# A change to a kernel

A Trainium2 kernel in Tile. Each change is traced through the code before it is run; then its result is given, and at the end why.

## The inputs

The reference program's inputs, by name, type and shape:

~~~text
L0_attn_x: float32 [2, 4096, 256]
L0_attn_time_mix_k: float32 [256]
L0_attn_time_mix_v: float32 [256]
L0_attn_time_mix_r: float32 [256]
L0_attn_W_k: float32 [256, 256]
L0_attn_W_v: float32 [256, 256]
L0_attn_W_r: float32 [256, 256]
L0_attn_W_o: float32 [256, 256]
L0_attn_time_decay: float32 [256]
L0_attn_time_first: float32 [256]
L0_ffn_w1_w: float32 [1024, 256]
L0_ffn_w1_s: float32 [1024]
L0_ffn_w2_w: float32 [1024, 256]
L0_ffn_w2_s: float32 [1024]
L0_ffn_h1_w: float32 [1024, 1024]
L0_ffn_h1_s: float32 [1024]
L0_ffn_h2_w: float32 [1024, 1024]
L0_ffn_h2_s: float32 [1024]
L0_ffn_w3_w: float32 [256, 1024]
L0_ffn_w3_s: float32 [256]
~~~

## The kernel

This version passes the check below.

~~~python
from contextlib import ExitStack
import concourse.bass as bass
import concourse.tile as tile
from concourse import mybir
from concourse._compat import with_exitstack
F32 = mybir.dt.float32
F32R = mybir.dt.float32r
AF = mybir.ActivationFunctionType
ALU = mybir.AluOpType
P = 128
B, T, D, HID = 2, 4096, 256, 1024
TS = 512
ND = D // P
NH = HID // P
NT = T // TS
PIECE = 512
LN_EPS = 1e-5
NEG_CLAMP = -30.0
WKV_EPS = 1e-9
LOG_ZERO = -3.0e38
MK, MV, MR, DECAY, FIRST, S3 = (ND * n for n in range(6))
S1, S2, SH1, SH2 = (6 * ND + NH * n for n in range(4))
NVEC = 6 * ND + 4 * NH
@with_exitstack
def tile_rwkv_block(
    ctx: ExitStack,
    tc: tile.TileContext,
    x: bass.AP,
    vecs: bass.AP,
    w_attn: bass.AP,
    w1: bass.AP,
    w2: bass.AP,
    h1: bass.AP,
    h2: bass.AP,
    w3: bass.AP,
    out: bass.AP,
):
    nc = tc.nc
    flags = ctx.enter_context(tc.tile_pool(name="flags", bufs=1))
    with ExitStack() as inner:
        inexact = split_block(inner, tc, flags, x, vecs, w_attn, w1, w2, h1, h2, w3, out)
    count = nc.values_load(inexact, min_val=0, max_val=1)
    with tc.If(count > 0):
        with ExitStack() as inner:
            general_block(inner, tc, x, vecs, w_attn, w1, w2, h1, h2, w3, out)
def split_block(ctx, tc, flags, x, vecs, w_attn, w1, w2, h1, h2, w3, out):
    nc = tc.nc
    tensor, vector, scalar = nc.tensor, nc.vector, nc.scalar
    const = ctx.enter_context(tc.tile_pool(name="const", bufs=1))
    xpool = ctx.enter_context(tc.tile_pool(name="x", bufs=3))
    wide = ctx.enter_context(tc.tile_pool(name="wide", bufs=4))
    one = ctx.enter_context(tc.tile_pool(name="one", bufs=1))
    tmp = ctx.enter_context(tc.tile_pool(name="tmp", bufs=3))
    hid = ctx.enter_context(tc.tile_pool(name="hid", bufs=16))
    stream = ctx.enter_context(tc.tile_pool(name="stream", bufs=3))
    dram = ctx.enter_context(tc.tile_pool(name="dram", bufs=1, space=bass.MemoryType.DRAM))
    ps_attn = ctx.enter_context(tc.tile_pool(name="ps_attn", bufs=3, space=bass.MemoryType.PSUM))
    ps_sum = ctx.enter_context(tc.tile_pool(name="ps_sum", bufs=1, space=bass.MemoryType.PSUM))
    ps_ffn = ctx.enter_context(tc.tile_pool(name="ps_ffn", bufs=4, space=bass.MemoryType.PSUM))
    tiles = [(b, n) for b in range(B) for n in range(NT)]
    def hbm(t, b, n):
        return t[b, :, n * TS : (n + 1) * TS].rearrange("(h p) t -> p h t", p=P)
    def parts(i):
        n = 2 if i == 0 else 1
        return [slice(k * TS // n, (k + 1) * TS // n) for k in range(n)]
    def load_x(i):
        x_sb = xpool.tile([P, ND, TS], F32, tag="x", name="x_sb")
        queues = {0: (nc.sync, nc.scalar), 1: (nc.scalar,)}.get(i, (nc.gpsimd,))
        for p, queue in zip(parts(i), queues):
            queue.dma_start(out=x_sb[:, :, p], in_=hbm(x, *tiles[i])[:, :, p])
        return x_sb
    loaded = {i: load_x(i) for i in range(2)}
    vec = const.tile([P, NVEC], F32, name="vec")
    nc.sync.dma_start(out=vec, in_=vecs)
    wa_sb = const.tile([P, 4, ND, D], F32, name="wa_sb")
    nc.sync.dma_start(out=wa_sb, in_=w_attn)
    w1_sb = const.tile([P, ND, HID], F32R, name="w1_sb")
    w2_sb = const.tile([P, ND, HID], F32R, name="w2_sb")
    h1_sb = const.tile([P, NH, HID], F32R, name="h1_sb")
    w3_sb = const.tile([P, NH, D], F32R, name="w3_sb")
    h2_hbm = dram.tile([NH, P, NH, P], F32R, name="h2_hbm")
    for sb, src in ((w1_sb, w1), (w2_sb, w2), (h1_sb, h1)):
        nc.gpsimd.dma_start(out=sb, in_=src)
    for f in range(NH):
        nc.gpsimd.dma_start(out=h2_hbm[f], in_=h2[:, :, f * P : (f + 1) * P])
    nc.gpsimd.dma_start(out=w3_sb, in_=w3)
    eps = const.tile([P, 1], F32, name="eps")
    vector.memset(eps, LN_EPS)
    root = const.tile([P, 1], F32, name="root")
    def load_sqrt_table():
        return scalar.activation(root, eps, AF.Sqrt)
    load_sqrt_table()
    mean_w = const.tile([P, P], F32, name="mean_w")
    vector.memset(mean_w, 1.0 / D)
    mean_wr = const.tile([P, P], F32R, name="mean_wr")
    scalar.activation(mean_wr, mean_w, AF.Copy)
    unmix = const.tile([P, 3 * ND], F32, name="unmix")
    vector.tensor_scalar(unmix, vec[:, 0 : 3 * ND], -1.0, 1.0, ALU.mult, ALU.add)
    prev = const.tile([P, ND, 1], F32, name="prev")
    log_max = const.tile([P, ND], F32, name="log_max")
    numer = const.tile([P, ND], F32, name="numer")
    pieces = []
    for sb, src in ((w1_sb, w1), (w2_sb, w2), (h1_sb, h1), (w3_sb, w3)):
        n = src.shape[1] * src.shape[2] // PIECE
        sb, src = (t.rearrange("p a b -> p (a b)") for t in (sb, src))
        pieces += [(sb[:, k * PIECE : (k + 1) * PIECE], src[:, k * PIECE : (k + 1) * PIECE]) for k in range(n)]
    rounded = const.tile([P, len(pieces) + NH * (NH * P // PIECE)], F32, name="rounded")
    found = iter(range(rounded.shape[1]))
    def compare(kept, given, shape):
        raw = tmp.tile(shape, F32, tag="full", name="raw")
        nc.gpsimd.dma_start(out=raw, in_=given)
        j = next(found)
        vector.scalar_tensor_tensor(
            raw, raw, 1.0, kept.bitcast(F32), ALU.mult, ALU.not_equal, accum_out=rounded[:, j : j + 1]
        )
    def col(base, j):
        return vec[:, base + j : base + j + 1]
    def product(psum, weights, src):
        n = len(src)
        for c in range(n):
            tensor.matmul(psum, weights(c), src[c], start=c == 0, stop=c == n - 1)
    def split_product(psum, weights, src):
        n = len(src)
        for c in range(n):
            hi, lo = src[c]
            tensor.matmul(psum, weights(c), hi, start=c == 0, stop=False)
            tensor.matmul(psum, weights(c), lo, start=False, stop=c == n - 1)
    def split(hi, lo, full):
        scalar.activation(hi, full, AF.Copy)
        vector.tensor_tensor(lo, full, hi.bitcast(F32), ALU.subtract)
    def average(psum, both, busy):
        if busy:
            pieces = one.tile([P, 2, TS], F32R, tag="sums", name="sums")
            split(pieces[:, 0, :], pieces[:, 1, :], both)
            split_product(psum, lambda c: mean_wr, [(pieces[:, 0, :], pieces[:, 1, :])])
        else:
            tensor.matmul(psum, mean_w, both, start=True, stop=True)
    def column_mean(src, mean, tag, parts, busy):
        both = one.tile([P, TS], F32, tag=tag, name="both")
        for p in parts:
            vector.tensor_tensor(both[:, p], src[:, 0, p], src[:, 1, p], ALU.add)
            average(mean[:, p], both[:, p], busy)
    def layernorm(src, mean, xc, tag, parts, busy):
        for p in parts:
            for h in range(ND):
                vector.tensor_tensor(xc[:, h, p], src[:, h, p], mean[:, p], ALU.subtract)
        yield
        sq = wide.tile([P, ND, TS], F32, tag="wide", name="sq")
        var = ps_sum.tile([P, TS], F32, tag="ps", name="var")
        rstd = one.tile([P, TS], F32, tag=tag, name="rstd")
        for p in parts:
            scalar.activation(sq[:, :, p], xc[:, :, p], AF.Square)
            marks["sq"] = vector.tensor_tensor(sq[:, 0, p], sq[:, 0, p], sq[:, 1, p], ALU.add)
            average(var[:, p], sq[:, 0, p], busy)
        for p in parts:
            scalar.activation(rstd[:, p], var[:, p], AF.Sqrt, bias=eps)
        yield
        for p in parts:
            vector.reciprocal(rstd[:, p], rstd[:, p])
            for h in range(ND):
                vector.tensor_tensor(xc[:, h, p], xc[:, h, p], rstd[:, p], ALU.mult)
        yield
    def wkv(h, k, v, r, y, parts, first):
        w, u = col(DECAY, h), col(FIRST, h)
        lm = one.tile([P, TS + 1], F32, tag="lm", name="lm")
        num = one.tile([P, TS + 1], F32, tag="num", name="num")
        if first:
            vector.memset(lm[:, 0:1], LOG_ZERO)
            vector.memset(num[:, 0:1], 0.0)
        else:
            vector.tensor_copy(lm[:, 0:1], log_max[:, h : h + 1])
            vector.tensor_copy(num[:, 0:1], numer[:, h : h + 1])
        def after(p):
            return slice(p.start + 1, p.stop + 1)
        sc = one.tile([P, 2, TS], F32, tag="sc", name="sc")
        so = one.tile([P, 2, TS], F32, tag="so", name="so")
        for p in parts:
            vector.tensor_tensor_scan(
                lm[:, after(p)], w.to_broadcast([P, p.stop - p.start]), k[:, p], lm[:, p.start : p.start + 1],
                ALU.add, ALU.max,
            )
            vector.scalar_tensor_tensor(sc[:, 1, p], lm[:, p], w, k[:, p], ALU.add, ALU.subtract)
            vector.tensor_scalar(sc[:, 0, p], sc[:, 1, p], NEG_CLAMP, 0.0, ALU.max, ALU.min)
            vector.tensor_scalar(sc[:, 1, p], sc[:, 1, p], 0.0, -NEG_CLAMP, ALU.max, ALU.min)
            scalar.activation(sc[:, 0, p], sc[:, 0, p], AF.Exp)
            scalar.activation(sc[:, 1, p], sc[:, 1, p], AF.Exp, scale=-1.0)
            vector.scalar_tensor_tensor(so[:, 1, p], k[:, p], u, lm[:, p], ALU.add, ALU.subtract)
            vector.tensor_scalar(so[:, 1, p], so[:, 1, p], NEG_CLAMP, -NEG_CLAMP, ALU.max, ALU.min)
        vector.tensor_copy(log_max[:, h : h + 1], lm[:, TS:])
        for p in parts:
            scalar.activation(so[:, 0, p], so[:, 1, p], AF.Sigmoid, scale=-1.0)
            scalar.activation(so[:, 1, p], so[:, 1, p], AF.Sigmoid)
            marks["sigmoid"] = scalar.activation(r[:, p], r[:, p], AF.Sigmoid)
        yield
        for p in parts:
            vector.tensor_tensor(sc[:, 1, p], sc[:, 1, p], v[:, p], ALU.mult)
            vector.tensor_tensor_scan(
                num[:, after(p)], sc[:, 0, p], sc[:, 1, p], num[:, p.start : p.start + 1], ALU.mult, ALU.add
            )
        vector.tensor_copy(numer[:, h : h + 1], num[:, TS:])
        yield
        for p in parts:
            vector.tensor_tensor(so[:, 0, p], so[:, 0, p], num[:, p], ALU.mult)
            vector.tensor_tensor(so[:, 1, p], so[:, 1, p], v[:, p], ALU.mult)
            vector.tensor_tensor(so[:, 0, p], so[:, 0, p], so[:, 1, p], ALU.add)
            vector.tensor_tensor(y[:, h, p], so[:, 0, p], r[:, p], ALU.mult)
        yield
    def normalise(i):
        x_sb = loaded.pop(i)
        if i + 1 < len(tiles) and i > 0:
            loaded[i + 1] = load_x(i + 1)
        pool, tag = (ps_ffn, "pf") if i == 1 else (ps_sum, "ps")
        mean = pool.tile([P, TS], F32, tag=tag, name="mean")
        column_mean(x_sb, mean, "rstd1", parts(i), i > 0)
        if i == 1:
            yield
        xn = one.tile([P, ND, TS + 1], F32, tag="xn", name="xn")
        if tiles[i][1] == 0:
            vector.memset(xn[:, :, 0:1], 0.0)
        else:
            vector.tensor_copy(xn[:, :, 0:1], prev)
        yield from layernorm(x_sb, mean, xn[:, :, 1:], "rstd1", parts(i), i > 0)
        vector.tensor_copy(prev, xn[:, :, TS:])
        normal[i] = (x_sb, xn)
    def attention(i):
        first, ps_of = tiles[i][1] == 0, parts(i)
        x_sb, xn = normal.pop(i)
        mixed = []
        for m in range(3):
            mx = wide.tile([P, ND, TS], F32, tag="wide", name="mx")
            for p in ps_of:
                for h in range(ND):
                    j = m * ND + h
                    if i == 0:
                        scalar.activation(mx[:, h, p], xn[:, h, p], AF.Copy, scale=unmix[:, j : j + 1])
                    else:
                        vector.tensor_scalar(mx[:, h, p], xn[:, h, p], unmix[:, j : j + 1], None, ALU.mult)
                    vector.scalar_tensor_tensor(
                        mx[:, h, p], xn[:, h, p.start + 1 : p.stop + 1], vec[:, j : j + 1], mx[:, h, p],
                        ALU.mult, ALU.add,
                    )
            mixed.append(mx)
            yield
        y = wide.tile([P, ND, TS], F32, tag="wide", name="y")
        for h in range(ND):
            kvr = []
            for m, name in enumerate("kvr"):
                pool, tag = (ps_ffn, "pf") if i == 0 and h and name != "r" else (ps_attn, "pa")
                ps = pool.tile([P, TS], F32, tag=tag, name="ps_" + name)
                for p in ps_of:
                    product(
                        ps[:, p],
                        lambda c, m=m: wa_sb[:, m, c, h * P : (h + 1) * P],
                        [mixed[m][:, c, p] for c in range(ND)],
                    )
                kvr.append(ps)
            yield
            yield from wkv(h, *kvr, y, ps_of, first)
        for h in range(ND):
            ps = ps_attn.tile([P, TS], F32, tag="pa", name="ps_o")
            for p in ps_of:
                product(
                    ps[:, p],
                    lambda c: wa_sb[:, 3, c, h * P : (h + 1) * P],
                    [y[:, c, p] for c in range(ND)],
                )
                vector.tensor_tensor(x_sb[:, h, p], x_sb[:, h, p], ps[:, p], ALU.add)
        yield
        if i == 0:
            with tc.issue_after(marks["sigmoid"].ins):
                load_sqrt_table()
        mean = ps_sum.tile([P, TS], F32, tag="ps", name="mean")
        column_mean(x_sb, mean, "rstd2", ps_of, i > 0)
        x2 = wide.tile([P, ND, TS], F32, tag="wide", name="x2")
        yield from layernorm(x_sb, mean, x2, "rstd2", ps_of, i > 0)
        x2_hi = one.tile([P, ND, TS], F32R, tag="x2_hi", name="x2_hi")
        x2_lo = one.tile([P, ND, TS], F32R, tag="x2_lo", name="x2_lo")
        for p in ps_of:
            split(x2_hi[:, :, p], x2_lo[:, :, p], x2[:, :, p])
        got[i] = (x_sb, [(x2_hi[:, c, :], x2_lo[:, c, :]) for c in range(ND)])
    def hidden():
        return (
            hid.tile([P, TS], F32R, tag="hi", name="hi"),
            hid.tile([P, TS], F32R, tag="lo", name="lo"),
        )
    def ffn(i, x1, x2):
        checks = pieces[2 * (i - 1) : 2 * i] if i > 0 else []
        ha = []
        for f in range(NH):
            fs = slice(f * P, (f + 1) * P)
            pa = ps_ffn.tile([P, TS], F32, tag="pf", name="pa")
            split_product(pa, lambda c: w1_sb[:, c, fs], x2)
            pb = ps_ffn.tile([P, TS], F32, tag="pf", name="pb")
            split_product(pb, lambda c: w2_sb[:, c, fs], x2)
            full = tmp.tile([P, TS], F32, tag="full", name="gated")
            scalar.activation(full, pa, AF.Silu, scale=col(S1, f))
            vector.scalar_tensor_tensor(full, pb, col(S2, f), full, ALU.mult, ALU.mult)
            hi, lo = hidden()
            split(hi, lo, full)
            ha.append((hi, lo))
            yield
        for layer, scales in enumerate((SH1, SH2)):
            src, ha = ha, []
            for f in range(NH):
                fs = slice(f * P, (f + 1) * P)
                if layer == 1:
                    block = stream.tile([P, NH, P], F32R, tag="h2", name="h2_sb")
                    nc.sync.dma_start(out=block.bitcast(F32), in_=h2_hbm[f].bitcast(F32))
                ps = ps_ffn.tile([P, TS], F32, tag="pf", name="ph")
                split_product(ps, lambda c: block[:, c, :] if layer else h1_sb[:, c, fs], src)
                hi, lo = hidden()
                scalar.activation(hi, ps, AF.Gelu, scale=col(scales, f))
                full = tmp.tile([P, TS], F32, tag="full", name="full")
                scalar.activation(full, ps, AF.Gelu, scale=col(scales, f))
                vector.tensor_tensor(lo, full, hi.bitcast(F32), ALU.subtract)
                ha.append((hi, lo))
                if layer == 0 and f % 4 == 0 and checks:
                    compare(*checks.pop(), [P, PIECE])
                if layer == 1 and i == f + 1:
                    n = PIECE // P
                    for c in range(0, NH, n):
                        compare(block[:, c : c + n, :], h2[:, c : c + n, fs], [P, n, P])
                yield
        for h in range(ND):
            ps = ps_ffn.tile([P, TS], F32, tag="pf", name="po")
            split_product(ps, lambda c: w3_sb[:, c, h * P : (h + 1) * P], ha)
            vector.scalar_tensor_tensor(
                x1[:, h, :], ps, col(S3, h), x1[:, h, :], ALU.mult, ALU.add
            )
            yield
        nc.gpsimd.dma_start(out=hbm(out, *tiles[i]), in_=x1)
    def run(steps):
        for _ in steps:
            pass
    normal, got, marks = {}, {}, {}
    here, second = normalise(0), normalise(1)
    for _ in range(2):
        next(here)
    with tc.issue_after(marks["sq"].ins):
        next(second)
    run(here)
    here = attention(0)
    for _ in range(ND + 1 + 4 * ND + 3):
        next(here)
    with tc.issue_after(marks["sq"].ins):
        next(second)
    run(here)
    for i in range(len(tiles)):
        ahead = attention(i + 1) if i + 1 < len(tiles) else iter(())
        further = normalise(i + 2) if i + 2 < len(tiles) else iter(())
        for step, _ in enumerate(ffn(i, *got.pop(i))):
            if step >= NH:
                next(ahead, None)
            if i == 0 and step % 2:
                next(second, None)
            if step > 2 * NH - 2 and step % 2:
                next(further, None)
        run(ahead)
        run(further)
    assert len(pieces) <= 2 * (len(tiles) - 1)
    total = flags.tile([P, 1], F32, name="total")
    vector.tensor_reduce(total, rounded, mybir.AxisListType.X, ALU.add)
    everywhere = ps_attn.tile([P, 1], F32, tag="pa", name="everywhere")
    tensor.matmul(everywhere, mean_w, total, start=True, stop=True)
    inexact = flags.tile([P, 1], mybir.dt.int32, name="inexact")
    vector.tensor_scalar(inexact, everywhere, 0.0, None, ALU.is_gt)
    return inexact[0:1, 0:1]
def general_block(
    ctx: ExitStack,
    tc: tile.TileContext,
    x: bass.AP,
    vecs: bass.AP,
    w_attn: bass.AP,
    w1: bass.AP,
    w2: bass.AP,
    h1: bass.AP,
    h2: bass.AP,
    w3: bass.AP,
    out: bass.AP,
):
    nc = tc.nc
    tensor, vector, scalar = nc.tensor, nc.vector, nc.scalar
    const = ctx.enter_context(tc.tile_pool(name="const", bufs=1))
    xpool = ctx.enter_context(tc.tile_pool(name="x", bufs=2))
    wide = ctx.enter_context(tc.tile_pool(name="wide", bufs=4))
    one = ctx.enter_context(tc.tile_pool(name="one", bufs=1))
    two = ctx.enter_context(tc.tile_pool(name="two", bufs=2))
    hid = ctx.enter_context(tc.tile_pool(name="hid", bufs=2))
    ps_attn = ctx.enter_context(tc.tile_pool(name="ps_attn", bufs=3, space=bass.MemoryType.PSUM))
    ps_ffn = ctx.enter_context(tc.tile_pool(name="ps_ffn", bufs=5, space=bass.MemoryType.PSUM))
    tiles = [(b, n) for b in range(B) for n in range(NT)]
    def hbm(t, b, n):
        return t[b, :, n * TS : (n + 1) * TS].rearrange("(h p) t -> p h t", p=P)
    def load_x(i):
        x_sb = xpool.tile([P, ND, TS], F32, tag="x", name="x_sb")
        nc.sync.dma_start(out=x_sb, in_=hbm(x, *tiles[i]))
        return x_sb
    loaded = {0: load_x(0)}
    vec = const.tile([P, NVEC], F32, name="vec")
    nc.sync.dma_start(out=vec, in_=vecs)
    wa_sb = const.tile([P, 4, ND, D], F32, name="wa_sb")
    nc.sync.dma_start(out=wa_sb, in_=w_attn)
    w1_sb = const.tile([P, ND, HID], F32, name="w1_sb")
    w2_sb = const.tile([P, ND, HID], F32, name="w2_sb")
    h1_sb = const.tile([P, NH, HID], F32, name="h1_sb")
    h2_sb = const.tile([P, NH, HID], F32, name="h2_sb")
    w3_sb = const.tile([P, NH, D], F32, name="w3_sb")
    for sb, src in ((w1_sb, w1), (w2_sb, w2), (h1_sb, h1), (h2_sb, h2), (w3_sb, w3)):
        nc.sync.dma_start(out=sb, in_=src)
    mean_w = const.tile([P, P], F32, name="mean_w")
    vector.memset(mean_w, 1.0 / D)
    eps = const.tile([P, 1], F32, name="eps")
    vector.memset(eps, LN_EPS)
    unmix = const.tile([P, 3 * ND], F32, name="unmix")
    vector.tensor_scalar(unmix, vec[:, 0 : 3 * ND], -1.0, 1.0, ALU.mult, ALU.add)
    prev = const.tile([P, ND, 1], F32, name="prev")
    log_max = const.tile([P, ND], F32, name="log_max")
    numer = const.tile([P, ND], F32, name="numer")
    def col(base, j):
        return vec[:, base + j : base + j + 1]
    def product(psum, weights, src):
        n = len(src)
        for c in range(n):
            tensor.matmul(psum, weights(c), src[c], start=c == 0, stop=c == n - 1)
    def layernorm(src, dst, xc):
        mean = ps_attn.tile([P, TS], F32, tag="pa", name="mean")
        product(mean, lambda c: mean_w, [src[:, h, :] for h in range(ND)])
        for h in range(ND):
            vector.tensor_tensor(xc[:, h, :], src[:, h, :], mean, ALU.subtract)
        yield
        sq = wide.tile([P, ND, TS], F32, tag="wide", name="sq")
        scalar.activation(sq, xc, AF.Square)
        var = ps_attn.tile([P, TS], F32, tag="pa", name="var")
        product(var, lambda c: mean_w, [sq[:, h, :] for h in range(ND)])
        rstd = one.tile([P, TS], F32, tag="rstd", name="rstd")
        scalar.activation(rstd, var, AF.Sqrt, bias=eps)
        yield
        vector.reciprocal(rstd, rstd)
        for h in range(ND):
            vector.tensor_tensor(dst[:, h, :], xc[:, h, :], rstd, ALU.mult)
        yield
    def wkv(h, k, v, r, y, first):
        w, u = col(DECAY, h), col(FIRST, h)
        lm = one.tile([P, TS + 1], F32, tag="lm", name="lm")
        num = one.tile([P, TS + 1], F32, tag="num", name="num")
        if first:
            vector.memset(lm[:, 0:1], LOG_ZERO)
            vector.memset(num[:, 0:1], 0.0)
        else:
            vector.tensor_copy(lm[:, 0:1], log_max[:, h : h + 1])
            vector.tensor_copy(num[:, 0:1], numer[:, h : h + 1])
        vector.tensor_tensor_scan(
            lm[:, 1:], w.to_broadcast([P, TS]), k, lm[:, 0:1], ALU.add, ALU.max
        )
        vector.tensor_copy(log_max[:, h : h + 1], lm[:, TS:])
        old, new = lm[:, :TS], lm[:, 1:]
        sc = two.tile([P, 2, TS], F32, tag="sc", name="sc")
        vector.scalar_tensor_tensor(sc[:, 0, :], old, w, new, ALU.add, ALU.subtract)
        vector.tensor_tensor(sc[:, 1, :], k, new, ALU.subtract)
        vector.tensor_scalar(sc, sc, NEG_CLAMP, None, ALU.max)
        scalar.activation(sc, sc, AF.Exp)
        peak = one.tile([P, TS], F32, tag="peak", name="peak")
        vector.scalar_tensor_tensor(peak, k, u, old, ALU.add, ALU.max)
        so = two.tile([P, 2, TS], F32, tag="sc", name="so")
        vector.tensor_tensor(so[:, 0, :], old, peak, ALU.subtract)
        vector.scalar_tensor_tensor(so[:, 1, :], k, u, peak, ALU.add, ALU.subtract)
        vector.tensor_scalar(so, so, NEG_CLAMP, None, ALU.max)
        scalar.activation(so, so, AF.Exp)
        yield
        vector.tensor_tensor(sc[:, 1, :], sc[:, 1, :], v, ALU.mult)
        vector.tensor_tensor_scan(
            num[:, 1:], sc[:, 0, :], sc[:, 1, :], num[:, 0:1], ALU.mult, ALU.add
        )
        vector.tensor_copy(numer[:, h : h + 1], num[:, TS:])
        den = one.tile([P, TS], F32, tag="den", name="den")
        vector.tensor_tensor(den, so[:, 0, :], so[:, 1, :], ALU.add)
        vector.tensor_scalar(den, den, WKV_EPS, None, ALU.add)
        yield
        vector.reciprocal(den, den)
        vector.tensor_tensor(so[:, 0, :], so[:, 0, :], num[:, :TS], ALU.mult)
        vector.tensor_tensor(so[:, 1, :], so[:, 1, :], v, ALU.mult)
        yield
        vector.tensor_tensor(so[:, 0, :], so[:, 0, :], so[:, 1, :], ALU.add)
        vector.tensor_tensor(so[:, 0, :], so[:, 0, :], den, ALU.mult)
        vector.tensor_tensor(y[:, h, :], so[:, 0, :], r, ALU.mult)
        yield
    def attention(i, got):
        first = tiles[i][1] == 0
        x_sb = loaded.pop(i)
        if i + 1 < len(tiles):
            loaded[i + 1] = load_x(i + 1)
        xn = one.tile([P, ND, TS + 1], F32, tag="xn", name="xn")
        if first:
            vector.memset(xn[:, :, 0:1], 0.0)
        else:
            vector.tensor_copy(xn[:, :, 0:1], prev)
        xc = wide.tile([P, ND, TS], F32, tag="wide", name="xc")
        yield from layernorm(x_sb, xn[:, :, 1:], xc)
        vector.tensor_copy(prev, xn[:, :, TS:])
        mixed = []
        for m in range(3):
            mx = wide.tile([P, ND, TS], F32, tag="wide", name="mx")
            for h in range(ND):
                j = m * ND + h
                part = one.tile([P, TS], F32, tag="part", name="part")
                vector.tensor_scalar(part, xn[:, h, :TS], unmix[:, j : j + 1], None, ALU.mult)
                vector.scalar_tensor_tensor(
                    mx[:, h, :], xn[:, h, 1:], vec[:, j : j + 1], part, ALU.mult, ALU.add
                )
            mixed.append([mx[:, h, :] for h in range(ND)])
            yield
        y = wide.tile([P, ND, TS], F32, tag="wide", name="y")
        for h in range(ND):
            kvr = []
            for m, name in enumerate("kvr"):
                ps = ps_attn.tile([P, TS], F32, tag="pa", name="ps_" + name)
                product(ps, lambda c, m=m: wa_sb[:, m, c, h * P : (h + 1) * P], mixed[m])
                sb = one.tile([P, TS], F32, tag=name, name=name)
                scalar.activation(sb, ps, AF.Sigmoid if name == "r" else AF.Copy)
                kvr.append(sb)
            yield
            yield from wkv(h, *kvr, y, first)
        x1 = two.tile([P, ND, TS], F32, tag="x1", name="x1")
        for h in range(ND):
            ps = ps_attn.tile([P, TS], F32, tag="pa", name="ps_o")
            product(
                ps,
                lambda c: wa_sb[:, 3, c, h * P : (h + 1) * P],
                [y[:, c, :] for c in range(ND)],
            )
            vector.tensor_tensor(x1[:, h, :], x_sb[:, h, :], ps, ALU.add)
        yield
        x2 = one.tile([P, ND, TS], F32, tag="x2", name="x2")
        yield from layernorm(x1, x2, x2)
        got[i] = (x1, x2)
    def ffn(i, x1, x2):
        src = [x2[:, c, :] for c in range(ND)]
        ha = hid.tile([P, NH, TS], F32, tag="hid", name="ha")
        for f in range(NH):
            fs = slice(f * P, (f + 1) * P)
            pa = ps_ffn.tile([P, TS], F32, tag="pf", name="pa")
            product(pa, lambda c: w1_sb[:, c, fs], src)
            pb = ps_ffn.tile([P, TS], F32, tag="pf", name="pb")
            product(pb, lambda c: w2_sb[:, c, fs], src)
            gate = two.tile([P, TS], F32, tag="gate", name="gate")
            scalar.activation(gate, pa, AF.Silu, scale=col(S1, f))
            vector.scalar_tensor_tensor(ha[:, f, :], pb, col(S2, f), gate, ALU.mult, ALU.mult)
            yield
        for weights, scales in ((h1_sb, SH1), (h2_sb, SH2)):
            src = [ha[:, c, :] for c in range(NH)]
            ha = hid.tile([P, NH, TS], F32, tag="hid", name="ha")
            for f in range(NH):
                ps = ps_ffn.tile([P, TS], F32, tag="pf", name="ph")
                product(ps, lambda c: weights[:, c, f * P : (f + 1) * P], src)
                scalar.activation(ha[:, f, :], ps, AF.Gelu, scale=col(scales, f))
                yield
        src = [ha[:, c, :] for c in range(NH)]
        for h in range(ND):
            ps = ps_ffn.tile([P, TS], F32, tag="pf", name="po")
            product(ps, lambda c: w3_sb[:, c, h * P : (h + 1) * P], src)
            vector.scalar_tensor_tensor(
                x1[:, h, :], ps, col(S3, h), x1[:, h, :], ALU.mult, ALU.add
            )
            yield
        nc.sync.dma_start(out=hbm(out, *tiles[i]), in_=x1)
    got = {}
    for _ in attention(0, got):
        pass
    for i in range(len(tiles)):
        ahead = attention(i + 1, got) if i + 1 < len(tiles) else iter(())
        for _ in ffn(i, *got.pop(i)):
            next(ahead, None)
        for _ in ahead:
            pass
def kernel(**inputs):
    import numpy as _np
    import concourse.bacc as _bacc
    import concourse.tile as _tile
    from concourse.bass_utils import run_bass_kernel_spmd as _run
    given = {k: _np.asarray(v) for k, v in inputs.items()}
    def vector(name):
        return given[name].reshape(-1, P).T
    def weights(name):
        w = given[name]
        return w.T.reshape(-1, P, w.shape[0]).transpose(1, 0, 2)
    arrays = {
        "x": given["L0_attn_x"].transpose(0, 2, 1),
        "vecs": _np.concatenate(
            [vector("L0_attn_time_" + n) for n in ("mix_k", "mix_v", "mix_r", "decay", "first")]
            + [vector(f"L0_ffn_{n}_s") for n in ("w3", "w1", "w2", "h1", "h2")],
            axis=1,
        ),
        "w_attn": _np.stack([weights("L0_attn_W_" + n) for n in "kvro"], axis=1),
    }
    for n in ("w1", "w2", "h1", "h2", "w3"):
        arrays[n] = weights(f"L0_ffn_{n}_w")
    arrays = {f"in_{n}": _np.ascontiguousarray(a) for n, a in arrays.items()}
    nc = _bacc.Bacc("TRN2", target_bir_lowering=False, num_devices=1)
    args = [nc.dram_tensor(n, a.shape, F32, kind="ExternalInput").ap() for n, a in arrays.items()]
    args.append(nc.dram_tensor("out", (B, D, T), F32, kind="ExternalOutput").ap())
    with _tile.TileContext(nc) as tc:
        tile_rwkv_block(tc, *args)
    r = _run(nc, [arrays], core_ids=[0])
    return _np.ascontiguousarray(_np.asarray(r.results[0]["out"]).transpose(0, 2, 1))
~~~

## The check

Each version is built for the chip and then run in the instruction-level simulator with its race detector on. The run must end, and the outputs must be finite and agree with the reference within bounds. A version can fail by a data race, a semaphore race, a deadlock, NaN or inf, wrong values, a read of memory that it has not written, or a refusal by the build. The simulator fills memory that was never written with NaN and refuses most reads of bytes that still belong to an earlier tile. Tile gives a tile its slot at its first write; tiles of one tag take their slots in the order in which the code first writes them, while other ready work may be reordered; a deadlock over slots is found when the kernel is built.

## Change 1, to the kernel above

~~~diff
--- before.py
+++ after.py
@@ -127,7 +127,7 @@
             tensor.matmul(psum, weights(c), lo, start=False, stop=c == n - 1)
     def split(hi, lo, full):
         scalar.activation(hi, full, AF.Copy)
-        vector.tensor_tensor(lo, full, hi.bitcast(F32), ALU.subtract)
+        marks["split"] = vector.tensor_tensor(lo, full, hi.bitcast(F32), ALU.subtract)
     def average(psum, both, busy):
         if busy:
             pieces = one.tile([P, 2, TS], F32R, tag="sums", name="sums")
@@ -189,8 +189,8 @@
         vector.tensor_copy(log_max[:, h : h + 1], lm[:, TS:])
         for p in parts:
             scalar.activation(so[:, 0, p], so[:, 1, p], AF.Sigmoid, scale=-1.0)
-            scalar.activation(so[:, 1, p], so[:, 1, p], AF.Sigmoid)
-            marks["sigmoid"] = scalar.activation(r[:, p], r[:, p], AF.Sigmoid)
+            marks["sigmoid"] = scalar.activation(so[:, 1, p], so[:, 1, p], AF.Sigmoid)
+            scalar.activation(r[:, p], r[:, p], AF.Sigmoid)
         yield
         for p in parts:
             vector.tensor_tensor(sc[:, 1, p], sc[:, 1, p], v[:, p], ALU.mult)
@@ -338,13 +338,16 @@
         next(here)
     with tc.issue_after(marks["sq"].ins):
         next(second)
-    run(here)
+    with tc.issue_after(marks["split"].ins):
+        run(here)
     here = attention(0)
-    for _ in range(ND + 1 + 4 * ND + 3):
+    for _ in range(3 + 4 * ND + 3):
         next(here)
     with tc.issue_after(marks["sq"].ins):
         next(second)
     run(here)
+    with tc.issue_after(marks["split"].ins):
+        next(second)
     for i in range(len(tiles)):
         ahead = attention(i + 1) if i + 1 < len(tiles) else iter(())
         further = normalise(i + 2) if i + 2 < len(tiles) else iter(())
~~~

### Trace

1. The diff, hunk by hunk.
 - `split`: the Vector subtract that writes `lo` is now also stored as `marks["split"]`. No buffer changes.
 - `wkv`: `marks["sigmoid"]` now names the Scalar activation on `so[:, 1, p]` instead of the one on `r[:, p]`. The operands and code order stay.
 - Prologue, first part: `run(here)` of `normalise(0)` now stands inside `tc.issue_after(marks["split"].ins)`. It touches Vector instructions on `rstd` (pool `one`, tag `rstd1`), `xn` and `prev`.
 - Prologue, count: `ND + 1 + 4 * ND + 3` becomes `3 + 4 * ND + 3`.
 - Prologue, last part: one extra `next(second)` under `issue_after(marks["split"].ins)`, after `attention(0)` has been run out.

2. Does `marks["split"]` exist at its first use? `normalise(0)` passes `busy` as `i > 0`, which is False, so its `average` takes the plain matmul and never calls `split`. The two `next(here)` steps therefore leave no such key. Next comes `next(second)`, the first step of `normalise(1)`: `column_mean(x_sb, mean, "rstd1", parts(i), i > 0)` with `busy` True. `parts(1)` has one slice, so `average` runs once and calls `split(pieces[:, 0, :], pieces[:, 1, :], both)`. After that `if i == 1: yield` stops the step. The key is set, with no KeyError. It names a Vector subtract of tile 1 that reads `both` and `hi`.

3. Where does `normalise(0)` stand when `run(here)` begins? For i = 0 the `if i == 1` yield is skipped. The first `next` ends at the yield after the `xc` subtractions. The second ends after `scalar.activation(rstd[:, p], var[:, p], AF.Sqrt, bias=eps)` for two parts. What is left for `run(here)` is, on Vector, `vector.reciprocal(rstd[:, p], rstd[:, p])`, the multiplications `xc[:, h, p], xc[:, h, p], rstd[:, p]`, and `vector.tensor_copy(prev, xn[:, :, TS:])`. For two parts that is 2 reciprocals, 4 multiplications and 1 copy. All are on the engine of the marked subtract, so each gets an edge that puts it behind that subtract.

4. Which slots do the two sides share? Pool `one` has `bufs=1`. Under tag `rstd1` the code first writes, in order:
 - `both` of tile 0, from `column_mean(x_sb, mean, "rstd1", ...)`;
 - `rstd` of tile 0, from `rstd = one.tile([P, TS], F32, tag=tag, name="rstd")` with `tag` equal to `"rstd1"`;
 - `both` of tile 1, in the first step of `second`.
 These three share a single slot. `both` of tile 1 is first written by `vector.tensor_tensor(both[:, p], src[:, 0, p], src[:, 1, p], ALU.add)`, and it can be placed only once `rstd` of tile 0 is released. A release depends on all accessors of the tile.

5. Does anything after the marked point still access `rstd` of tile 0? Yes: the 2 reciprocals and 4 multiplications of step 3. They are traced after `both` of tile 1, but they belong to the earlier tile, so the release waits for them. Before the change nothing tied them to tile 1. They needed only the Sqrt results and could be scheduled ahead of the blocked add, after which the slot was free.

6. With the change the dependences are these:
 - the reciprocal of `rstd` (tile 0) waits for the marked subtract, by the new edge;
 - the marked subtract reads `full`, which is `both` of tile 1, and `hi`, which `scalar.activation(hi, full, AF.Copy)` produces from the same `both`;
 - `both` of tile 1 waits for the single `rstd1` slot;
 - the slot waits for the release of `rstd` of tile 0, hence for the multiplications, which read what the reciprocal wrote.
 This is a closed ring.

7. Can the ring be broken by another slot or another order? A second buffer would break it, but `one` is made with `bufs=1`. A different tag would too, but `normalise` passes `"rstd1"` to both `column_mean` and `layernorm`; `"rstd2"` belongs to `attention`. If `both` of tile 1 were placed before `rstd` of tile 0, the order would differ, but tiles of one tag are first written in code order and the Sqrt write is traced first. The edge being NoSync does not help: it still orders the scheduling of the later instruction behind the earlier one, and all of these stand in one Vector order. The ring holds on every schedule.

8. Could the marked subtract be one that does not need the blocked slot? Between step 2 and the new `with`, no other call to `split` occurs, since `average` for tile 0 is not busy and `attention(0)` has not begun. The argument `marks["split"].ins` is evaluated on entry, so it is tile 1's subtract. The finding stands.

9. Remaining places, briefly. The count: with ND = 2 both forms give 14. `attention` yields 3 times for mixing, 4 per head for 8, once after the output projection, then inside `layernorm`; 14 stops after the Sqrt of the second normalisation. The change is neutral here.

10. The sigmoid mark: it now names the `so[:, 1, p]` activation of the last part and head, traced before the `r` activation. `load_sqrt_table` is held only behind the former. It writes `root` from `eps`, and no result uses `root`. The Trainium skill's page on ScalarE's activation LUTs says a compiler pass puts a table load before each activation that needs one, so the two may swap at a cost in time and not in value. This closes.

11. The last `next(second)`: here `marks["split"]` is the final `x2_lo` subtract of `attention(0)`, since `run(here)` ended with those splits. `normalise(1)` then traces its Square, variance and Sqrt. The Vector work in that step, including the `sq` add, waits for `x2_lo`, which depends on `x2` of tile 0. `x2` is first written before `sq` of tile 1 in tag `wide`, and the splits of tile 0 need no tile of this step, so no ring appears. Later `next(second, None)` calls tolerate the shorter generator.

12. Weighing: the fault of steps 4 to 7 is met on every schedule, and it is met while slots are being handed out. The other hunks add nothing that would be met earlier. The forecast is a deadlock over the `rstd1` slot, found when the kernel is built: tile 0's reciprocals wait for tile 1's split, which waits for the slot that those reciprocals and multiplications must free.

Verdict before the run: it deadlocks (chance of passing: 3 in 100).

### Result

The version deadlocked.

~~~text
DeadlockException: Deadlock detected!
Tile lm_270 (needed by I-272, InstMemset from kernel.py::168) is waiting for a slot of tag 'lm' (without tag= or offset=, a tile's tag is its name) of pool 'one' (bufs=1); all of that tag's slots are held by lm_213.
Tile num_271 (needed by I-273, InstMemset from kernel.py::169) is waiting for a slot of tag 'num' (without tag= or offset=, a tile's tag is its name) of pool 'one' (bufs=1); all of that tag's slots are held by num_214.
Tile both_156 (needed by I-157, InstTensorTensor from kernel.py::141) is waiting for a slot of tag 'rstd1' of pool 'one' (bufs=1); all of that tag's slots are held by rstd_144.
Tile h2_sb_884 (needed by I-885, InstDMACopy from kernel.py::308) is waiting for a slot of tag 'h2' of pool 'stream' (bufs=3); all of that tag's slots are held by h2_sb_773, h2_sb_816, h2_sb_855.
Tile x_sb_759 (needed by I-760, InstDMACopy from kernel.py::70) is waiting for a slot of tag 'x' of pool 'x' (bufs=3); all of that tag's slots are held by x_sb_153, x_sb_90, x_sb_93.
If the tiles on a line above must be live at the same time, raise bufs= for their tag or give some of them another tag.
  line 604, in kernel: with _tile.TileContext(nc) as tc:
~~~

## Why change 1 failed

Another version passed the same check. Against the failing version:

~~~diff
--- before.py
+++ after.py
@@ -211,7 +211,7 @@
             loaded[i + 1] = load_x(i + 1)
         pool, tag = (ps_ffn, "pf") if i == 1 else (ps_sum, "ps")
         mean = pool.tile([P, TS], F32, tag=tag, name="mean")
-        column_mean(x_sb, mean, "rstd1", parts(i), i > 0)
+        column_mean(x_sb, mean, "rstd2" if i == 1 else "rstd1", parts(i), i > 0)
         if i == 1:
             yield
         xn = one.tile([P, ND, TS + 1], F32, tag="xn", name="xn")
~~~

The message's third `Tile` line shows the slot wait in the cycle: `both_156`, needed by an InstTensorTensor, waits for tag `rstd1` of pool `one` (bufs=1), held by `rstd_144`. `rstd_144` is tile 0's `rstd`, written by the Sqrt activations. Its remaining accessors are in `run(here)`: `vector.reciprocal(rstd[:, p], rstd[:, p])` for each part and the multiplications that follow.

The change wraps `run(here)` in `tc.issue_after(marks["split"].ins)`. The only split traced by then is tile 1's, inside `average` for `both_156`. So the reciprocals and multiplications wait for the split, the split reads `both_156`, `both_156` waits for the slot, and the slot waits for those multiplications. The deciding rule comes from the code and the message: one slot per tag at bufs=1, and an `issue_after` edge on instructions whose completion frees that slot.

The `lm`, `num`, `h2` and `x` lines name other tiles left waiting; likely they are stalled behind this ring.

In the passing kernel the same tag sharing stood, but `run(here)` carried no edge, so tile 0 could finish and release `rstd1` first. The repair gives tile 1's `both` the tag `rstd2`. The first holder of `rstd2` in code order is then that `both` itself, since `attention(0)` is traced later, so the split no longer needs tile 0's `rstd`. That cures the cycle and keeps the ordering edge.

On a chip. The build stops while the instructions are being ordered, so no program exists and nothing reaches a chip.

The trace in hindsight. The forecast was right. Steps 4 to 6 decided it; the message confirms the pair `both_156` and `rstd_144`.

Step 7 holds: "A different tag would too, but `normalise` passes `"rstd1"` to both `column_mean` and `layernorm`; `"rstd2"` belongs to `attention`". The failing code does pass those tags, and the passing version bears out that a different tag breaks the ring: at that point `rstd2` has no earlier holder, and it is the tag that version uses. The ring in the failing code still stands.

The counts hold: 2 reciprocals, 4 multiplications and 1 copy in step 3; 14 in step 9 with ND = 2.

The closings of steps 10 and 11 are not reached by this build. The passing version keeps those lines and passes the check.

To carry over. When an `issue_after` edge is put on instructions of an earlier tile, check whether the marked instruction reads a later tile that needs a single-slot tag those same instructions must release.
